# A change to a kernel

A Trainium2 kernel in raw Bass. Each change is traced through the code before it is run; then its result is given, and at the end why.

## The inputs

The reference program's inputs, by name, type and shape:

~~~text
x: float32 [6250, 256]
src: int32 [106250]
dst: int32 [106250]
edge_attr_256: float32 [106250, 256]
L0_gnn_Wq: float32 [256, 256]
L0_gnn_bq: float32 [256]
L0_gnn_Wk: float32 [256, 256]
L0_gnn_bk: float32 [256]
L0_gnn_Wv: float32 [256, 256]
L0_gnn_bv: float32 [256]
L0_gnn_We: float32 [256, 256]
L0_gnn_Ws: float32 [256, 256]
L0_gnn_bs: float32 [256]
L0_ffn_Wg: float32 [256, 8]
L0_ffn_bg: float32 [8]
L0_ffn_bias: float32 [8]
L0_ffn_W1: float32 [8, 256, 512]
L0_ffn_b1: float32 [8, 512]
L0_ffn_W2: float32 [8, 512, 256]
L0_ffn_b2: float32 [8, 256]
~~~

## The kernel

This version passes the check below. Parts that the changes do not touch are left out, as marked.

~~~python
from contextlib import ExitStack
import concourse.bass as bass
from concourse import mybir
F32 = mybir.dt.float32
I32 = mybir.dt.int32
ALU = mybir.AluOpType
ACT = mybir.ActivationFunctionType
AX_X = mybir.AxisListType.X
P = 128
H = 8
CH = 16
BIG = 1.0e30
PAD_DST = 1 << 20
LN_EPS = 1e-5
N_KV = 4
N_A = 4
N_W = 4
# ... lines 18 to 20 left out
def gnn_ffn(nc, x, src, dst, edge_attr, Wq, bq, Wk, bk, Wv, bv, We, Ws, bs, Wg, bg, gbias, W1, b1, W2, b2, out):
    N, D = x.shape
    E = edge_attr.shape[0]
    C = D // H
    KD = D // P
    NT = ceil_div(N, P)
    ET = ceil_div(E, P)
    NTAIL = N - (NT - 1) * P
    ETAIL = E - (ET - 1) * P
    NR = NT * P
    NCH = ceil_div(NT + ET - 1, CH)
    NCH += 1 - NCH % 2
    IT = NCH * CH
# ... lines 34 to 36 left out
    CP = C + 1
    UW = H * CP
# ... lines 39 to 42 left out
    with ExitStack() as ctx:
        def sb(name, shape, dt=F32, c=ctx):
            return c.enter_context(nc.sbuf_tensor(name, shape, dt))
        def sem(name, c=ctx):
            return c.enter_context(nc.semaphore(name))
        def counters(c, **credits):
            sems = {n: sem(n, c) for n in credits}
            def at(name, i):
                return i + (credits[name] + 1)
            def grant(eng, *names):
                for n in names:
                    eng.sem_inc(sems[n], credits[n])
            return sems, at, grant
        def dram(name, shape, dt=F32):
            return nc.dram_tensor(name, shape, dt, kind="Internal").ap()
# ... lines 58 to 61 left out
        kv_table = dram("kv_table", (NR, 2 * D))
# ... lines 63 to 67 left out
        iota_free = sb("iota_free", [P, P])
        iota_part = sb("iota_part", [P, 1])
        src_idx = sb("src_idx", [P, IT], I32)
        dst_loc = sb("dst_loc", [P, IT])
        mask = sb("mask", [P, IT])
        item_node_tile = sb("item_node_tile", [1, IT], I32)
        item_row = sb("item_row", [1, IT], I32)
        chunk_tile = sb("chunk_tile", [P, NCH])
        with ExitStack() as c1:
            def sb1(name, shape, dt=F32):
                return sb(name, shape, dt, c1)
            def ps1(name, shape):
                return c1.enter_context(nc.psum_tensor(name, shape, F32))
# ... lines 81 to 127 left out
            gathered = [sem(f"gathered_{n}", c1) for n in ("run", "src", "sel")]
# ... lines 129 to 140 left out
            def _(sp):
                with nc.allow_non_contiguous_dma(reason="the short tail row of the edge lists"):
# ... lines 143 to 157 left out
                    for b in range(IB):
                        n = rows_in(b)
                        sp.dma_start(run_table[b * P:b * P + n, :, :],
                                     run_f[0:n, b:b + 1, :].to_broadcast([n, H, P])).then_inc(run_written, 16)
                    sp.wait_ge(run_written, 16 * IB)
            @block.gpsimd
            def _(pool):
# ... lines 165 to 167 left out
                nc.gpsimd.tensor_copy(pad_run[:, :], last_dst[:, :].to_broadcast([1, P])).then_inc(pads_set, 1)
# ... lines 169 to 175 left out
                for rows, got, got_sem in ((run_rows, run_g, gathered[0]), (src_rows, src_g, gathered[1]),
                                           (sel_rows, sel_g, gathered[2])):
                    for b in range(IB):
                        n = rows_in(b)
                        nc.gpsimd.indirect_dma_start(
                            out=got[0:n, b, :], out_offset=None, in_=rows,
                            in_offset=bass.IndirectOffsetOnAxis(ap=t_idx[0:n, b:b + 1], axis=0)).then_inc(got_sem, 16)
            @block.vector
            def _(dve):
# ... lines 185 to 220 left out
                else:
                    dve.sem_inc(t_idx_ready, 1)
                if IB > nf:
                    v.tensor_scalar(t_idx[0:n, nf:IB], t_item[0:n, nf:IB], float(ET - 1), None, ALU.min).then_inc(t_idx_ready, 1)
                else:
                    dve.sem_inc(t_idx_ready, 1)
# ... lines 227 to 279 left out
        acc = sb("acc", [P, NT + 1, UW], F32, c_acc)
        def flat(ap):
            return ap.rearrange("p j d -> p (j d)")
        with ExitStack() as c2:
            def sb2(name, shape, dt=F32):
                return sb(name, shape, dt, c2)
            def ps2(name, shape):
                return c2.enter_context(nc.psum_tensor(name, shape, F32))
# ... lines 288 to 305 left out
            s, at, grant = counters(c2, loaded=0, ln_step=0, var_ready=0, sd_ready=0, xn_ready=0, xn_turned=2, xnT_ready=2,
# ... lines 307 to 317 left out
            def _(sp):
                for i, w in enumerate((Wq, Wk, Wv, Ws)):
                    sp.dma_start(w4[:, :, i * D:(i + 1) * D], w.rearrange("(k p) n -> p k n", p=P)).then_inc(s["loaded"], 16)
                for i, b in enumerate((bq, bk, bv, bs)):
                    sp.dma_start(b4[:, i * D:(i + 1) * D],
                                 b.rearrange("(o n) -> o n", o=1).to_broadcast([P, D])).then_inc(s["loaded"], 16)
# ... lines 324 to 326 left out
                def store(j, par):
                    sp.wait_ge(s["kv_out_ready"], at("kv_out_ready", j))
                    sp.dma_start(kv_table[bass.ds(j * P, P), :], kv_out[par][:, :]).then_inc(stored[par], 16)
                    sp.wait_ge(s["skip_out_ready"], at("skip_out_ready", j))
                    sp.dma_start(skip_table[bass.ds(j * P, P), :], skip_out[par][:, :]).then_inc(stored[par], 16)
# ... lines 332 to 335 left out
            def _(act):
                grant(act, "xnT_ready")
                act_pace = s["dve_pace"]
                def tile(j, par):
                    act.wait_ge(s["var_ready"], at("var_ready", j))
                    act.sem_inc(act_pace, 1)
# ... lines 342 to 347 left out
            def _(pe):
                grant(pe, "xn_turned", "projected")
# ... lines 350 to 368 left out
            def _(dve):
                v = nc.vector
                grant(dve, "q_out", "kv_out_ready", "skip_half")
# ... lines 372 to 374 left out
                def layernorm(j, par):
                    n = [0]
                    def then(ins):
# ... lines 378 to 380 left out
                        dve.sem_inc(s["dve_pace"], 1)
                    xj = flat(x_sb[:, :, :])[:, bass.ds(j * D, D)]
# ... lines 383 to 391 left out
                    assert n[0] == LN_STEPS
                    dve.wait_ge(s["xn_turned"], at("xn_turned", j - 2))
                    v.tensor_scalar(xn[par][:, :], xj, mv[:, 0:1], rstd[:, 0:1], ALU.subtract, ALU.mult).then_inc(s["xn_ready"], 1)
                def evacuate(j, par, first=False):
# ... lines 396 to 400 left out
                    v.tensor_tensor(flat(q_sb[:, :, :])[:, bass.ds(j * D, D)], ps_p[par][:, 0:D], b4[:, 0:D], ALU.add).then_inc(s["q_out"], 1)
                    dve.wait_ge(s["skip_half"], at("skip_half", j))
                    v.tensor_tensor(skip_out[par][:, :], skip_out[par][:, :], flat(x_sb[:, :, :])[:, bass.ds(j * D, D)],
# ... lines 404 to 409 left out
                pairs = (NT - 3) // 2
                with dve.Fori(0, pairs) as g:
# ... lines 412 to 415 left out
                for j in range(2 * pairs + 2, NT):
# ... lines 417 to 419 left out
        with ExitStack() as c3:
            def sb3(name, shape, dt=F32):
                return sb(name, shape, dt, c3)
            def ps3(name, shape):
                return c3.enter_context(nc.psum_tensor(name, shape, F32))
            KW = 2 * P + H
            we_sb = sb3("we_sb", [P, KD, D])
            a_ring = sb3("a_ring", [P, N_A, D])
            kv_ring = sb3("kv_ring", [P, N_KV, 2 * D])
            aT = [sb3(f"aT{i}", [P, D + P]) for i in range(2)]
            kq = [sb3(f"kq{i}", [P, D]) for i in range(2)]
            kqq = [sb3(f"kqq{i}", [P, D]) for i in range(2)]
            ve = sb3("ve", [P, 2, CH, UW])
            sel = sb3("sel", [P, 2, CH, P])
# ... lines 434 to 440 stand in the diff
            head_m = sb3("head_m", [P, 1], I32)
            pp8_i = sb3("pp8_i", [P, 1], I32)
            head = sb3("head", [P, 1])
            part8 = sb3("part8", [P, 1])
            am = sb3("am", [P, P])
            resets = sb3("resets", [P, P + 1])
            off_first = sb3("off_first", [P, P])
            off_last = sb3("off_last", [P, P])
            key_f = sb3("key_f", [P, 1])
            key_l = sb3("key_l", [P, 1])
            key_prev = sb3("key_prev", [P, 1])
# ... lines 452 to 454 left out
            diag_f = sb3("diag_f", [P, H])
# ... lines 456 to 464 left out
            node_key = sb3("node_key", [P, 1])
            pick = sb3("pick", [P, 1])
            unpick = sb3("unpick", [P, 1])
            carry = sb3("carry", [P, H])
            carry_d = sb3("carry_d", [P, H])
            carry_e = sb3("carry_e", [P, H])
            factor = sb3("factor", [P, H])
            ps_t = [ps3(f"ps_t3{i}", [P, 512]) for i in range(2)]
            ps_e = [ps3(f"ps_e{i}", [P, 512]) for i in range(2)]
            ps_u = [ps3(f"ps_u{i}", [P, 512]) for i in range(2)]
            ps_ak = ps3("ps_ak", [P, 512])
# ... lines 476 to 526 stand in the diff
                            sp.wait_ge(s["softmax_done"], at("softmax_done", c - 2))
                            sp.dma_start(run_c[par][:, :],
                                         run_table[bass.ds(c * CH, CH), :, :].rearrange("i h e -> (i h) e")).then_inc(run_loaded[par], 16)
                        row = sp.value_load(item_row[0:1, bass.ds(c * CH + i, 1)], min_val=0, max_val=E - P)
                        sp.wait_ge(s["a_turned"], at("a_turned", c * CH + (i - N_A)))
                        sp.dma_start(a_ring[:, i % N_A, :], edge_attr[bass.ds(row, P), :]).then_inc(a_loaded[i % N_A], 16)
                over_chunks(sp, load)
            @block.gpsimd
            def _(pool):
# ... lines 536 to 570 stand in the diff
                        elif kind == "softmax" and i == 4:
                            act.wait_ge(s["weighted"], at("weighted", (c - 2) * CH - 1))
                            act.sem_inc(s["act_pace"], 1)
# ... lines 574 to 583 stand in the diff
                grant(pe, "a_turned", "e_ready", "summed", "shifted_turned")
                pe.wait_ge(s["const_loaded"], 16)
                def turn(c, par, i):
                    pe.wait_ge(a_loaded[i % N_A], c * (16 * CH // N_A) + 16 * (i // N_A + 1))
                    pe.wait_ge(s["sel_ready"], at("sel_ready", c * CH + i))
                    pe.wait_ge(s["aT_ready"], at("aT_ready", c * CH + (i - 2)))
                    for k in range(KD):
                        t.transpose(ps_t[i % 2][:, k * P:(k + 1) * P], a_ring[:, i % N_A, k * P:(k + 1) * P], ident[:, :])
                    t.transpose(ps_t[i % 2][:, D:D + P], sel[:, par, i, :], ident[:, :]).then_inc(s["a_turned"], 1)
                def project(c, i):
                    n = pe.value_load(item_node_tile[0:1, bass.ds(c * CH + i, 1)], min_val=0, max_val=NT)
                    pe.wait_ge(s["aT_ready"], at("aT_ready", c * CH + i))
                    pe.wait_ge(s["ve_added"], at("ve_added", c * CH + (i - 2)))
                    pe.wait_ge(s["kq_ready"], at("kq_ready", c * CH + (i - 2)))
                    for k in range(KD):
                        t.matmul(ps_e[i % 2][:, 0:D], aT[i % 2][:, k * P:(k + 1) * P], we_sb[:, k, :], start=(k == 0), stop=(k == KD - 1))
# ... lines 600 to 611 stand in the diff
                            t.matmul(ps_k, ones[:, :], diag_k[:, :], start=True, stop=True)
                            pe.wait_ge(s["am_ready"], at("am_ready", c - 1))
                            t.transpose(ps_a, am[:, :], ident[:, :]).then_inc(s["am_turned"], 1)
                        elif kind == "softmax" and i == 1:
                            pe.wait_ge(s["r_ready"], at("r_ready", c - 1))
                            t.matmul(ps_r, ones[:, :], diag_r[:, :], start=True, stop=True).then_inc(s["max_spread"], 1)
                        elif kind == "softmax" and i == 3:
                            pe.wait_ge(s["f_ready"], at("f_ready", c - 1))
# ... lines 620 to 636 stand in the diff
                v.memset(max_prev[:, :], -BIG).then_inc(s["setup"], 1)
                v.memset(key_prev[:, :], -1.0).then_inc(s["setup"], 1)
                dve.wait_ge(s["iotas"], 2)
                v.tensor_scalar(head_m[:, :], head_i[:, :], H - 1, None, ALU.bitwise_and).then_inc(s["setup"], 1)
                v.tensor_copy(part8[:, :], pp8_i[:, :]).then_inc(s["setup"], 1)
# ... lines 642 to 649 stand in the diff
                                    ALU.add).then_inc(s["alpha_ready"], 1)
                def score(c, par, i):
                    e = ps_e[i % 2][:, 0:D]
                    kv = kv_ring[:, i % N_KV, :]
                    dve.wait_ge(s["e_ready"], at("e_ready", c * CH + i))
                    dve.wait_ge(kv_loaded[i % N_KV], c * (16 * CH // N_KV) + 16 * (i // N_KV + 1))
                    v.tensor_tensor(kq[i % 2][:, :], kv[:, 0:D], e, ALU.add).then_inc(s["ke_added"], 1)
                    v.tensor_tensor(by_head(ve[:, par, i, :], CP)[:, :, 0:C], by_head(kv[:, D:2 * D], C), by_head(e, C),
                                    ALU.add).then_inc(s["ve_added"], 1)
                    if i:
                        reduce(c, par, i - 1)
                    dve.wait_ge(s["ke_added"], at("ke_added", c * CH + i))
# ... lines 662 to 668 stand in the diff
                        n[0] += 1
                        ins.then_inc(s["sm_step"], 1)
                    def settle():
                        dve.wait_ge(s["sm_step"], (c - 1) * sum(SM) + (sum(SM[:part]) + n[0]))
                    run = run_c[1 - par]
                    if part == 0:
                        dve.wait_ge(s["alpha_ready"], at("alpha_ready", c * CH - 1))
                        v.scalar_tensor_tensor(out=by_head(am[:, :], H), in0=by_head(alpha[1 - par][:, :], H), scalar=SCALE,
                                               in1=mask[:, bass.ds((c - 1) * CH, CH)][:, :, None].to_broadcast([P, CH, H]),
                                               op0=ALU.mult, op1=ALU.add).then_inc(s["am_ready"], 1)
                        dve.wait_ge(run_loaded[1 - par], (c - (2 - par)) * 8 + 16)
                        step(v.tensor_scalar(key_f[:, :], run[:, 0:1], float(H), head[:, 0:1], ALU.mult, ALU.add))
                        step(v.tensor_scalar(key_l[:, :], run[:, P - 1:P], float(H), head[:, 0:1], ALU.mult, ALU.add))
                        step(v.tensor_tensor(resets[:, 1:P], run[:, 1:P], run[:, 0:P - 1], ALU.not_equal))
                        step(v.tensor_scalar(off_first[:, :], run[:, :], run[:, 0:1], -BIG, ALU.not_equal, ALU.mult))
                        step(v.tensor_scalar(off_last[:, :], run[:, :], run[:, P - 1:P], -BIG, ALU.not_equal, ALU.mult))
                        settle()
                        step(v.tensor_scalar(resets[:, 1:P], resets[:, 1:P], -BIG, None, ALU.mult))
                        step(v.tensor_scalar(diag_k[:, 0:P], ident[:, :], key_f[:, 0:1], None, ALU.mult))
                        step(v.tensor_scalar(diag_k[:, P:2 * P], ident[:, :], key_l[:, 0:1], None, ALU.mult))
                        v.tensor_scalar(diag_k[:, 2 * P:], ident[:, P - H:P], key_prev[:, 0:1], None, ALU.mult).then_inc(s["keyed"], 1)
                    elif part == 1:
                        dve.wait_ge(s["am_turned"], at("am_turned", c - 1))
                        settle()
                        step(v.tensor_tensor_scan(out=scan_f[:, :], data0=resets[:, 0:P], data1=ps_a, initial=-BIG, op0=ALU.add, op1=ALU.max))
                        settle()
                        step(v.tensor_tensor_scan(out=scan_b[:, ::-1], data0=resets[:, P:0:-1], data1=scan_f[:, ::-1], initial=-BIG,
                                                  op0=ALU.add, op1=ALU.max))
                        step(v.tensor_scalar(diag_r[:, P:2 * P], ident[:, :], scan_f[:, P - 1:P], None, ALU.mult))
                        step(v.tensor_scalar(diag_r[:, 2 * P:], ident[:, P - H:P], max_prev[:, 0:1], None, ALU.mult))
                        settle()
                        v.tensor_scalar(diag_r[:, 0:P], ident[:, :], scan_b[:, 0:1], None, ALU.mult).then_inc(s["r_ready"], 1)
                        step(v.tensor_scalar(not_f[:, :], ps_k, key_f[:, 0:1], -BIG, ALU.not_equal, ALU.mult))
                        step(v.tensor_scalar(not_l[:, :], ps_k, key_l[:, 0:1], -BIG, ALU.not_equal, ALU.mult))
                    elif part == 2:
                        step(v.tensor_copy(keys2[:, 0:1], ps_k[:, 0:1]))
                        step(v.tensor_copy(keys2[:, 1:2], ps_k[:, 2 * P:2 * P + 1]))
                        dve.wait_ge(s["max_spread"], at("max_spread", c - 1))
                        settle()
                        step(v.tensor_copy(carry[:, :], ps_r[:, 2 * P:]))
                        step(v.tensor_tensor(not_f[:, :], not_f[:, :], ps_r, ALU.add))
                        step(v.tensor_tensor(not_l[:, :], not_l[:, :], ps_r, ALU.add))
                        settle()
                        step(v.tensor_reduce(max_f[:, :], not_f[:, :], AX_X, ALU.max))
                        step(v.tensor_reduce(max_l[:, :], not_l[:, :], AX_X, ALU.max))
                        settle()
                        v.tensor_scalar(diag_f[:, :], ident[:, 0:H], max_f[:, 0:1], None, ALU.mult).then_inc(s["f_ready"], 1)
                    elif part == 3:
                        step(v.scalar_tensor_tensor(out=scan_b[:, :], in0=off_first[:, :], scalar=max_f[:, 0:1], in1=scan_b[:, :],
                                                    op0=ALU.add, op1=ALU.max))
                        step(v.tensor_tensor(same[:, :], keys2[:, 0:1], keys2[:, 1:2], ALU.is_equal))
                        step(v.tensor_scalar(node_key[:, :], chunk_tile[:, bass.ds(c - 1, 1)], float(P * H), part8[:, 0:1],
                                             ALU.mult, ALU.add))
                        settle()
                        step(v.scalar_tensor_tensor(out=off_last[:, :], in0=off_last[:, :], scalar=max_l[:, 0:1], in1=scan_b[:, :],
                                                    op0=ALU.add, op1=ALU.max))
                        step(v.tensor_scalar(pick[:, :], node_key[:, :], keys2[:, 0:1], same[:, 0:1], ALU.is_equal, ALU.mult))
                        step(v.tensor_copy(max_prev[:, :], max_l[:, :]))
                        step(v.tensor_copy(key_prev[:, :], key_l[:, :]))
                        settle()
                        dve.wait_ge(s["shifted_turned"], at("shifted_turned", c - 2))
                        v.tensor_tensor(shifted[:, :], ps_a, off_last[:, :], ALU.subtract).then_inc(s["shifted_ready"], 1)
                        step(v.tensor_scalar(unpick[:, :], pick[:, :], -1.0, 1.0, ALU.mult, ALU.add))
# ... lines 732 to 772 stand in the diff
            def sb4(name, shape, dt=F32):
                return sb(name, shape, dt, c4)
            wg_sb = sb4("wg_sb", [P, KD, NE])
            bg_sb = sb4("bg_sb", [P, NE])
            gb_sb = sb4("gb_sb", [P, NE])
            bias_sb = sb4("bias_sb", [P, NE])
            zeros = sb4("zeros", [P, 5 * D])
            skip = [sb4(f"skip{i}", [P, D]) for i in range(2)]
            den = sb4("den", [P, H])
            inv = sb4("inv", [P, H])
            att = sb4("att", [P, D])
# ... lines 784 to 796 left out
            s, at, grant = counters(c4, loaded=0, zero_set=0, zeroed=0, skip_free=2, ln_step=0, var_ready=0, sd_ready=0,
                                    xn_ready=0, xn_turned=2, xn_kept=2, xnT_ready=2, gated=2, logits_ready=2, act_pace=0, dve_pace=0,
# ... lines 799 to 801 left out
            def over_tiles4(eng, emit):
                with eng.Fori(0, NT // 2) as g:
                    emit(g * 2, 0)
                    emit(g * 2 + 1, 1)
                if NT % 2:
                    emit(NT - 1, 0)
# ... lines 808 to 810 left out
            def _(sp):
                sp.dma_start(wg_sb[:, :, :], Wg.rearrange("(k p) n -> p k n", p=P)).then_inc(s["loaded"], 16)
                sp.dma_start(bg_sb[:, :], bg.rearrange("(o n) -> o n", o=1).to_broadcast([P, NE])).then_inc(s["loaded"], 16)
                sp.dma_start(gb_sb[:, :], gbias.rearrange("(o n) -> o n", o=1).to_broadcast([P, NE])).then_inc(s["loaded"], 16)
                def load(j, par):
                    sp.wait_ge(s["skip_free"], at("skip_free", j - 2))
                    sp.dma_start(skip[par][:, :], skip_table[bass.ds(j * P, P), :]).then_inc(skip_loaded[par], 16)
# ... lines 818 to 825 left out
            def _(act):
                grant(act, "xnT_ready", "xn_kept")
                def tile(j, par):
                    act.wait_ge(s["var_ready"], at("var_ready", j))
                    act.sem_inc(s["act_pace"], 1)
                    nc.scalar.activation(sd[:, :], vp[:, :], ACT.Sqrt).then_inc(s["sd_ready"], 1)
                    act.wait_ge(s["xn_ready"], at("xn_ready", j))
                    nc.scalar.copy(flat(xn2[:, :, :])[:, bass.ds(j * UW, D)], xnc[par][:, :]).then_inc(s["xn_kept"], 1)
# ... lines 834 to 838 left out
            def _(pe):
                grant(pe, "gated", "xn_turned")
# ... lines 841 to 856 left out
            def _(dve):
                v = nc.vector
                grant(dve, "skip_free", "logits_ready")
# ... lines 860 to 863 left out
                def node_tile(j, par):
                    n = [0]
                    def then(ins):
# ... lines 867 to 869 left out
                        dve.sem_inc(s["dve_pace"], 1)
                    u = flat(acc[:, :, :])[:, bass.ds(j * UW, UW)].rearrange("p (h c) -> p h c", c=CP)
                    xj = flat(x1[:, :, :])[:, bass.ds(j * D, D)]
# ... lines 873 to 879 left out
                    dve.sem_inc(s["dve_pace"], 1)
# ... lines 881 to 904 left out
        with ExitStack() as c5:
# ... lines 906 to 954 left out
            def _(dve):
# ... lines 956 to 966 left out
                dve.sem_inc(diff_ready, 1)
# ... lines 968 to 1009 left out
        with ExitStack() as c6:
# ... lines 1011 to 1013 left out
            def _(pool):
                for j in range(NT):
                    for k in range(TOP):
                        nc.gpsimd.indirect_dma_start(
                            out=sorted_x, out_offset=bass.IndirectOffsetOnAxis(ap=slot_i[:, k, j:j + 1], axis=0),
                            in_=xn2[:, j, 0:D], in_offset=None).then_inc(scattered, 16)
                pool.wait_ge(scattered, 16 * NT * TOP)
        c_acc.close()
        with ExitStack() as c7:
# ... lines 1023 to 1037 left out
            s, at, grant = counters(c7, loaded=0, x_turned=2, tT_ready=2, h_summed=2, hid_ready=2, h_turned=2, hT_ready=2,
# ... lines 1039 to 1049 left out
            def _(sp):
                def load(b, par):
                    sp.wait_ge(s["x_turned"], at("x_turned", b - 2))
                    sp.dma_start(t_in[par][:, :], sorted_x[bass.ds(b * P, P), :]).then_inc(x_loaded[par], 16)
# ... lines 1054 to 1060 left out
                sp.dma_start(b1_sb[:, :], b1.rearrange("(o e) f -> o (e f)", o=1).to_broadcast([P, NE * F])).then_inc(s["loaded"], 16)
                sp.dma_start(b2_sb[:, :], b2.rearrange("(o e) f -> o (e f)", o=1).to_broadcast([P, NE * D])).then_inc(s["loaded"], 16)
# ... lines 1063 to 1066 left out
            def _(act):
                grant(act, "tT_ready", "hT_ready")
                def emit(b, par):
                    act.wait_ge(s["x_turned"], at("x_turned", b))
                    act.wait_ge(s["h_summed"], at("h_summed", b - 2))
                    nc.scalar.copy(tT[par][:, :], ps_t[par][:, 0:D]).then_inc(s["tT_ready"], 1)
                    act.wait_ge(s["h_turned"], at("h_turned", b))
                    act.sem_inc(s["act_pace"], 1)
                    act.wait_ge(s["y_summed"], at("y_summed", b - 2))
                    act.sem_inc(s["act_pace"], 1)
                    nc.scalar.activation(hT[par][:, :], ps_ht[par][:, :], ACT.Relu).then_inc(s["hT_ready"], 1)
                    act.wait_ge(s["y_ready"], at("y_ready", b))
                    act.dma_start(sorted_y[bass.ds(b * P, P), :], y[par][:, :]).then_inc(y_stored[par], 16)
# ... lines 1080 to 1083 left out
            def _(pe):
                t = nc.tensor
                grant(pe, "x_turned", "h_summed", "h_turned", "y_summed")
                def emit(b, par):
                    pe.wait_ge(x_loaded[par], (b - par) * 8 + 16)
                    pe.wait_ge(s["tT_ready"], at("tT_ready", b - 2))
                    for k in range(KD):
                        last = t.transpose(ps_t[par][:, k * P:(k + 1) * P], t_in[par][:, k * P:(k + 1) * P], ident[:, :])
                    last.then_inc(s["x_turned"], 1)
                    if isinstance(b, int):
                        pe.wait_ge(s["loaded"], 16 * (KD + KF + 2))
                    ex = pe.value_load(block_expert[0:1, bass.ds(b, 1)], min_val=0, max_val=NE - 1)
                    pe.wait_ge(s["tT_ready"], at("tT_ready", b))
                    pe.wait_ge(s["hid_ready"], at("hid_ready", b - 2))
                    for k in range(KD):
                        last = t.matmul(ps_h[par][:, :], tT[par][:, k * P:(k + 1) * P], w1_sb[:, k, bass.ds(ex * F, F)],
                                        start=(k == 0), stop=(k == KD - 1))
                    last.then_inc(s["h_summed"], 1)
                    pe.wait_ge(s["hid_ready"], at("hid_ready", b))
                    pe.wait_ge(s["hT_ready"], at("hT_ready", b - 2))
                    for k in range(KF):
                        last = t.transpose(ps_ht[par][:, k * P:(k + 1) * P], hid[par][:, k * P:(k + 1) * P], ident[:, :])
                    last.then_inc(s["h_turned"], 1)
                    pe.wait_ge(s["hT_ready"], at("hT_ready", b))
                    pe.wait_ge(s["y_ready"], at("y_ready", b - 2))
                    for k in range(KF):
                        last = t.matmul(ps_y[par][:, 0:D], hT[par][:, k * P:(k + 1) * P], w2_sb[:, k, bass.ds(ex * D, D)],
                                        start=(k == 0), stop=(k == KF - 1))
                    last.then_inc(s["y_summed"], 1)
                over_blocks(pe, emit)
            @block.vector
            def _(dve):
                v = nc.vector
                grant(dve, "hid_ready", "y_ready")
                dve.sem_inc(y_stored[0], 16)
                dve.sem_inc(y_stored[1], 16)
                def emit(b, par):
                    if isinstance(b, int):
                        dve.wait_ge(s["loaded"], 16 * (KD + KF + 2))
                    ex = dve.value_load(block_expert[0:1, bass.ds(b, 1)], min_val=0, max_val=NE - 1)
                    dve.wait_ge(s["h_summed"], at("h_summed", b))
                    dve.wait_ge(s["h_turned"], at("h_turned", b - 2))
                    v.tensor_tensor(hid[par][:, :], ps_h[par][:, :], b1_sb[:, bass.ds(ex * F, F)], ALU.add).then_inc(s["hid_ready"], 1)
                    dve.wait_ge(s["y_summed"], at("y_summed", b))
                    dve.wait_ge(y_stored[par], (b - par) * 8 + 16)
                    v.tensor_tensor(y[par][:, :], ps_y[par][:, 0:D], b2_sb[:, bass.ds(ex * D, D)], ALU.add).then_inc(s["y_ready"], 1)
                over_blocks(dve, emit)
        with ExitStack() as c8:
            NG = 4
# ... lines 1133 to 1137 left out
            summed = sem("out_summed", c8)
# ... lines 1139 to 1141 left out
            def _(pool):
                for j in range(NT):
                    if j >= NG:
                        pool.wait_ge(summed, j - NG + 1)
                    for k in range(TOP):
                        nc.gpsimd.indirect_dma_start(
                            out=got[k][j % NG][:, :], out_offset=None, in_=sorted_y,
                            in_offset=bass.IndirectOffsetOnAxis(ap=slot_i[:, k, j:j + 1], axis=0)).then_inc(g_loaded[j % NG], 16)
            @block.vector
            def _(dve):
                for j in range(NT):
# ... lines 1153 to 1158 left out
                    nc.vector.scalar_tensor_tensor(out=o[j % NG][:, :], in0=got[1][j % NG][:, :], scalar=gate_w[:, 1, j:j + 1],
                                                   in1=half[j % 2][:, :], op0=ALU.mult, op1=ALU.add).then_inc(summed, 1)
            @block.sync
            def _(sp):
                for j in range(NT):
                    n = P if j < NT - 1 else NTAIL
                    sp.wait_ge(summed, j + 1)
# ... lines 1166 to 1171 left out
def kernel(**inputs):
# ... lines 1173 to 1178 left out
    for name in _INS:
        a = _np.ascontiguousarray(inputs[name])
        arrays[f"in_{name}"] = a
        args.append(nc.dram_tensor(f"in_{name}", a.shape, _mybir.dt.from_np(a.dtype), kind="ExternalInput").ap())
    n, d = inputs["x"].shape
    args.append(nc.dram_tensor("out_0", (n, d), F32, kind="ExternalOutput").ap())
# ... lines 1185 to 1187 left out
~~~

## The check

Each version is built for the chip and then run in the instruction-level simulator with its race detector on. The run must end, and the outputs must be finite and agree with the reference within bounds. A version can fail by a data race, a semaphore race, a deadlock, NaN or inf, wrong values, a read of memory that it has not written, or a refusal by the build. The simulator fills memory that was never written with NaN and refuses most reads of bytes that still belong to an earlier tile.

## Change 1, to the kernel above

~~~diff
--- before.py
+++ after.py
@@ -434,7 +434,7 @@
             alpha = [sb3(f"alpha{i}", [P, P]) for i in range(2)]
             w_ring = sb3("w_ring", [P, N_W, UW])
             idx_c = sb3("idx_c", [P, 2, CH], I32)
-            loc_c = sb3("loc_c", [P, 2, CH])
+            apart = [sb3(f"apart{i}", [P, P]) for i in range(2)]
             run_c = [sb3(f"run_c{i}", [P, P]) for i in range(2)]
             ea = [sb3(f"ea{i}", [P, P]) for i in range(2)]
             head_i = sb3("head_i", [P, 1], I32)
@@ -476,51 +476,55 @@
             ps_rx = ps3("ps_rx", [P, 512])
             ps_a, ps_k = ps_ak[:, 0:P], ps_ak[:, P:P + KW]
             ps_r, ps_x, ps_f = ps_rx[:, 0:KW], ps_rx[:, KW:KW + P], ps_rx[:, KW + P:KW + P + H]
-            s, at, grant = counters(c3, a_turned=N_A, aT_ready=2, e_ready=2, ke_added=N_KV, ve_added=N_KV, kq_ready=2,
-                                    alpha_ready=0, sel_ready=0, weighted=2 * CH, summed=2 * CH, acc_added=2,
-                                    idx_copied=0, loc_copied=0, am_ready=0, am_turned=0, keyed=0, r_ready=0,
-                                    max_spread=0, f_ready=0, shifted_ready=0, shifted_turned=1, ea_ready=1,
-                                    carry_ready=0, carry_exp=0, softmax_done=2,
+            s, at, grant = counters(c3, a_turned=N_A, aT_ready=2, e_ready=2, ke_added=0, ve_added=N_KV, kq_ready=2,
+                                    alpha_ready=0, apart_ready=0, sel_ready=0, weighted=2 * CH, summed=2 * CH, acc_added=2,
+                                    idx_copied=0, am_ready=0, am_turned=0, keyed=0, r_ready=0,
+                                    max_spread=0, f_ready=0, shifted_ready=0, shifted_turned=1, ea_ready=0, rescaled=2,
+                                    carry_ready=0, carry_exp=0, factor_ready=0, softmax_done=2,
                                     const_loaded=0, iotas=0, setup=0, sm_step=0,
-                                    act_pace=0, pool_pace=0)
+                                    act_pace=0, pool_pace=0, softmax_pace=0)
             a_loaded = [sem(f"a_loaded{i}", c3) for i in range(N_A)]
             kv_loaded = [sem(f"kv_loaded{i}", c3) for i in range(N_KV)]
             run_loaded = [sem(f"run_loaded{i}", c3) for i in range(2)]
             block = c3.enter_context(nc.Block())
-            FIRST_SUM = 5
-            def beside(i):
-                if i < 4:
-                    return [("softmax", i)]
-                if i < FIRST_SUM:
-                    return []
-                n = CH - FIRST_SUM
-                summed_at = [range((k - FIRST_SUM) * CH // n, (k - FIRST_SUM + 1) * CH // n) for k in range(CH)]
-                out = [("softmax", 4)] if i == FIRST_SUM else []
-                out += [("weigh", m) for m in summed_at[i]]
-                if i > FIRST_SUM:
-                    out += [("add", m) for m in summed_at[i - 1]]
-                if i == CH - 1:
-                    out += [("add", m) for m in summed_at[i]]
+            FIRST_WEIGH = 8
+            LAG = dict(weigh=FIRST_WEIGH + N_KV,
+                       sum=FIRST_WEIGH + 2,
+                       add=FIRST_WEIGH + 3)
+            assert max(LAG.values()) < CH
+            SM = [8, 6, 7, 8, 0]
+            PARTS = 6
+            def plan(scores=True, softmax=True, new=True, old=True, soft_lag=0, what=None):
+                out = []
+                for i in range(CH):
+                    if scores:
+                        out.append(("score", i, 0))
+                    if softmax and 0 <= i - soft_lag < PARTS:
+                        out.append(("softmax", i - soft_lag, 1))
+                    k = i - LAG.get(what, 0)
+                    if what and k >= 0 and new:
+                        out.append((what, k, 1))
+                    elif what and k < 0 and old:
+                        out.append((what, k + CH, 2))
                 return out
-            def plan(scores, rest, lag=0):
-                out = []
-                for i in range(CH + lag):
-                    if scores and i < CH:
-                        out.append(("score", i))
-                    if rest and i >= lag:
-                        out += beside(i - lag)
-                return out
-            def over_chunks(eng, emit, lag=0):
-                emit(0, 0, plan(True, False))
-                with eng.Fori(0, (NCH - 1) // 2) as g:
-                    emit(g * 2 + 1, 1, plan(True, True, lag))
-                    emit(g * 2 + 2, 0, plan(True, True, lag))
-                emit(NCH, NCH % 2, plan(False, True))
+            def by_head(ap, width):
+                return ap.rearrange("p (h c) -> p h c", c=width)
+            def over_chunks(eng, emit, **kw):
+                emit(0, 0, plan(softmax=False, new=False, old=False, **kw))
+                emit(1, 1, plan(old=False, **kw))
+                pairs = (NCH - 2) // 2
+                with eng.Fori(0, pairs) as g:
+                    emit(g * 2 + 2, 0, plan(**kw))
+                    emit(g * 2 + 3, 1, plan(**kw))
+                for c in range(2 + 2 * pairs, NCH):
+                    emit(c, c % 2, plan(**kw))
+                emit(NCH, NCH % 2, plan(scores=False, **kw))
+                emit(NCH + 1, (NCH + 1) % 2, plan(scores=False, softmax=False, new=False, **kw))
             @block.sync
             def _(sp):
                 sp.dma_start(we_sb[:, :, :], We.rearrange("(k p) n -> p k n", p=P)).then_inc(s["const_loaded"], 16)
                 def load(c, par, steps):
-                    for kind, i in steps:
+                    for kind, i, back in steps:
                         if kind != "score":
                             continue
                         if i == 0:
@@ -536,35 +540,55 @@
                 g = nc.gpsimd
                 g.iota(pp8_i[:, :], [[1, 1]], base=0, channel_multiplier=H).then_inc(s["iotas"], 1)
                 g.iota(head_i[:, :], [[1, 1]], base=0, channel_multiplier=1).then_inc(s["iotas"], 1)
-                def gather(c, par, steps):
-                    for kind, i in steps:
-                        if kind != "score":
-                            continue
-                        if i == 0:
-                            g.tensor_copy(idx_c[:, par, :], src_idx[:, bass.ds(c * CH, CH)]).then_inc(s["idx_copied"], 1)
-                            g.tensor_copy(loc_c[:, par, :], dst_loc[:, bass.ds(c * CH, CH)]).then_inc(s["loc_copied"], 1)
-                            pool.wait_ge(s["idx_copied"], at("idx_copied", c))
-                            pool.sem_inc(s["pool_pace"], 1)
-                            pool.wait_ge(s["loc_copied"], at("loc_copied", c))
-                            pool.sem_inc(s["pool_pace"], 1)
-                        pool.wait_ge(s["summed"], at("summed", c * CH + (i - 2 * CH)))
+                def gather(c, par, i):
+                    if i == 0:
+                        g.tensor_copy(idx_c[:, par, :], src_idx[:, bass.ds(c * CH, CH)]).then_inc(s["idx_copied"], 1)
+                        pool.wait_ge(s["idx_copied"], at("idx_copied", c))
                         pool.sem_inc(s["pool_pace"], 1)
-                        g.tensor_scalar(sel[:, par, i, :], iota_free[:, :], loc_c[:, par, i:i + 1], None,
-                                        ALU.is_equal).then_inc(s["sel_ready"], 1)
-                        pool.wait_ge(s["ve_added"], at("ve_added", c * CH + (i - N_KV)))
+                    pool.wait_ge(s["ve_added"], at("ve_added", c * CH + (i - N_KV)))
+                    pool.sem_inc(s["pool_pace"], 1)
+                    g.indirect_dma_start(out=kv_ring[:, i % N_KV, :], out_offset=None, in_=kv_table,
+                                         in_offset=bass.IndirectOffsetOnAxis(ap=idx_c[:, par, i:i + 1], axis=0)
+                                         ).then_inc(kv_loaded[i % N_KV], 16)
+                def weigh(c, par, i):
+                    m = c * CH + i
+                    if i == 0:
+                        pool.wait_ge(s["ea_ready"], at("ea_ready", c))
                         pool.sem_inc(s["pool_pace"], 1)
-                        pool.wait_ge(s["ke_added"], at("ke_added", c * CH + (i - N_KV)))
-                        pool.sem_inc(s["pool_pace"], 1)
-                        g.indirect_dma_start(out=kv_ring[:, i % N_KV, :], out_offset=None, in_=kv_table,
-                                             in_offset=bass.IndirectOffsetOnAxis(ap=idx_c[:, par, i:i + 1], axis=0)
-                                             ).then_inc(kv_loaded[i % N_KV], 16)
-                over_chunks(pool, gather)
+                    pool.wait_ge(s["summed"], at("summed", m - N_W))
+                    g.tensor_tensor(by_head(w_ring[:, i % N_W, :], CP), by_head(ve[:, par, i, :], CP),
+                                    ea[par][:, i * H:(i + 1) * H][:, :, None].to_broadcast([P, H, CP]),
+                                    ALU.mult).then_inc(s["weighted"], 1)
+                def emit(c, par, steps):
+                    for kind, i, back in steps:
+                        if kind == "score":
+                            gather(c, par, i)
+                        elif kind == "weigh":
+                            weigh(c - back, (par + back) % 2, i)
+                over_chunks(pool, emit, what="weigh")
             @block.scalar
             def _(act):
-                grant(act, "aT_ready", "ea_ready")
+                grant(act, "aT_ready")
+                def select(c, par, i):
+                    act.wait_ge(s["summed"], at("summed", c * CH + (i - 2 * CH)))
+                    act.sem_inc(s["act_pace"], 1)
+                    nc.scalar.activation(apart[i % 2][:, :], iota_free[:, :], ACT.Abs, scale=-1.0,
+                                         bias=dst_loc[:, bass.ds(c * CH + i, 1)]).then_inc(s["apart_ready"], 1)
+                    act.wait_ge(s["apart_ready"], at("apart_ready", c * CH + i))
+                    act.sem_inc(s["act_pace"], 1)
+                    nc.scalar.activation(sel[:, par, i, :], apart[i % 2][:, :], ACT.Relu, scale=-1.0,
+                                         bias=1.0).then_inc(s["sel_ready"], 1)
+                AHEAD = 2
                 def emit(c, par, steps):
-                    for kind, i in steps:
+                    for kind, i, back in steps:
                         if kind == "score":
+                            if isinstance(c, int) and c == 0 and i == 0:
+                                for k in range(AHEAD):
+                                    select(c, par, k)
+                            if i + AHEAD < CH:
+                                select(c, par, i + AHEAD)
+                            elif not (isinstance(c, int) and c == NCH - 1):
+                                select(c + 1, 1 - par, i + AHEAD - CH)
                             act.wait_ge(s["a_turned"], at("a_turned", c * CH + i))
                             act.wait_ge(s["e_ready"], at("e_ready", c * CH + (i - 2)))
                             nc.scalar.copy(aT[i % 2][:, :], ps_t[i % 2][:, 0:D + P]).then_inc(s["aT_ready"], 1)
@@ -574,10 +598,11 @@
                             act.wait_ge(s["shifted_turned"], at("shifted_turned", c - 1))
                             act.sem_inc(s["act_pace"], 1)
                             nc.scalar.activation(ea[1 - par][:, :], ps_x, ACT.Exp).then_inc(s["ea_ready"], 1)
+                        elif kind == "softmax" and i == 5:
                             act.wait_ge(s["carry_ready"], at("carry_ready", c - 1))
                             act.sem_inc(s["act_pace"], 1)
                             nc.scalar.activation(carry_e[:, :], carry_d[:, :], ACT.Exp).then_inc(s["carry_exp"], 1)
-                over_chunks(act, emit)
+                over_chunks(act, emit, soft_lag=2)
             @block.tensor
             def _(pe):
                 t = nc.tensor
@@ -600,12 +625,14 @@
                     t.matmul(ps_e[i % 2][:, D:2 * D], aT[i % 2][:, D:D + P], flat(q_sb[:, :, :])[:, bass.ds(n * D, D)],
                              start=True, stop=True).then_inc(s["e_ready"], 1)
                 def emit(c, par, steps):
-                    for kind, i in steps:
+                    for kind, i, back in steps:
                         if kind == "score":
-                            if i == 0:
+                            if isinstance(c, int) and c == 0 and i == 0:
                                 turn(c, par, 0)
                             if i + 1 < CH:
                                 turn(c, par, i + 1)
+                            elif not (isinstance(c, int) and c == NCH - 1):
+                                turn(c + 1, 1 - par, 0)
                             project(c, i)
                         elif kind == "softmax" and i == 0:
                             pe.wait_ge(s["keyed"], at("keyed", c - 1))
@@ -620,17 +647,17 @@
                             t.matmul(ps_f, ones[:, :], diag_f[:, :], start=True, stop=True)
                             pe.wait_ge(s["shifted_ready"], at("shifted_ready", c - 1))
                             t.transpose(ps_x, shifted[:, :], ident[:, :]).then_inc(s["shifted_turned"], 1)
-                        elif kind == "weigh":
-                            m = (c - 1) * CH + i
+                        elif kind == "sum":
+                            m = (c - back) * CH + i
                             pe.wait_ge(s["weighted"], at("weighted", m))
                             pe.wait_ge(s["acc_added"], at("acc_added", m - 2))
-                            t.matmul(ps_u[i % 2][:, 0:UW], sel[:, 1 - par, i, :], w_ring[:, i % N_W, :],
+                            t.matmul(ps_u[i % 2][:, 0:UW], sel[:, (par + back) % 2, i, :], w_ring[:, i % N_W, :],
                                      start=True, stop=True).then_inc(s["summed"], 1)
-                over_chunks(pe, emit, lag=1)
+                over_chunks(pe, emit, what="sum", soft_lag=2)
             @block.vector
             def _(dve):
                 v = nc.vector
-                grant(dve, "ke_added", "ve_added", "kq_ready", "weighted", "acc_added", "softmax_done")
+                grant(dve, "ve_added", "kq_ready", "acc_added", "rescaled", "softmax_done")
                 v.memset(acc[:, :, :], 0.0).then_inc(s["setup"], 1)
                 v.memset(ve[:, :, :, :], 1.0).then_inc(s["setup"], 1)
                 v.memset(resets[:, :], 0.0).then_inc(s["setup"], 1)
@@ -642,8 +669,6 @@
                 dve.wait_ge(s["setup"], 7)
                 v.tensor_copy(head[:, :], head_m[:, :]).then_inc(s["setup"], 1)
                 dve.wait_ge(s["setup"], 8)
-                def by_head(ap, width):
-                    return ap.rearrange("p (h c) -> p h c", c=width)
                 def reduce(c, par, i):
                     dve.wait_ge(s["kq_ready"], at("kq_ready", c * CH + i))
                     v.tensor_reduce(alpha[par][:, i * H:(i + 1) * H], by_head(kqq[i % 2][:, :], C), AX_X,
@@ -662,7 +687,6 @@
                     v.tensor_tensor(kqq[i % 2][:, :], kq[i % 2][:, :], ps_e[i % 2][:, D:2 * D], ALU.mult).then_inc(s["kq_ready"], 1)
                     if i == CH - 1:
                         reduce(c, par, i)
-                SM = [8, 6, 7, 8, 2]
                 def softmax(c, par, part):
                     n = [0]
                     def step(ins):
@@ -732,41 +756,36 @@
                     else:
                         dve.wait_ge(s["ea_ready"], at("ea_ready", c - 1))
                         v.tensor_tensor(carry_d[:, :], carry[:, :], ps_f, ALU.subtract).then_inc(s["carry_ready"], 1)
-                        dve.wait_ge(s["carry_exp"], at("carry_exp", c - 1))
-                        step(v.tensor_scalar(factor[:, :], carry_e[:, :], pick[:, 0:1], unpick[:, 0:1], ALU.mult, ALU.add))
-                        n0 = dve.value_load(item_node_tile[0:1, bass.ds((c - 1) * CH, 1)], min_val=0, max_val=NT)
-                        a = by_head(flat(acc[:, :, :])[:, bass.ds(n0 * UW, UW)], CP)
-                        settle()
-                        dve.wait_ge(s["acc_added"], at("acc_added", (c - 1) * CH - 1))
-                        step(v.tensor_tensor(a, a, factor[:, :, None].to_broadcast([P, H, CP]), ALU.mult))
-                        settle()
                         dve.sem_inc(s["softmax_done"], 1)
                     assert n[0] == SM[part], (part, n[0])
-                def weigh(c, par, i):
-                    m = (c - 1) * CH + i
-                    dve.wait_ge(s["ea_ready"], at("ea_ready", c - 1))
-                    dve.wait_ge(s["summed"], at("summed", m - N_W))
-                    v.tensor_tensor(by_head(w_ring[:, i % N_W, :], CP), by_head(ve[:, 1 - par, i, :], CP),
-                                    ea[1 - par][:, i * H:(i + 1) * H][:, :, None].to_broadcast([P, H, CP]),
-                                    ALU.mult).then_inc(s["weighted"], 1)
+                def rescale(c):
+                    dve.wait_ge(s["carry_exp"], at("carry_exp", c))
+                    v.tensor_scalar(factor[:, :], carry_e[:, :], pick[:, 0:1], unpick[:, 0:1], ALU.mult, ALU.add).then_inc(s["factor_ready"], 1)
+                    n0 = dve.value_load(item_node_tile[0:1, bass.ds(c * CH, 1)], min_val=0, max_val=NT)
+                    a = by_head(flat(acc[:, :, :])[:, bass.ds(n0 * UW, UW)], CP)
+                    dve.wait_ge(s["factor_ready"], at("factor_ready", c))
+                    dve.wait_ge(s["acc_added"], at("acc_added", c * CH - 1))
+                    v.tensor_tensor(a, a, factor[:, :, None].to_broadcast([P, H, CP]), ALU.mult).then_inc(s["rescaled"], 1)
+                    dve.wait_ge(s["rescaled"], at("rescaled", c))
+                    dve.sem_inc(s["softmax_pace"], 1)
                 def add(c, i):
-                    m = (c - 1) * CH + i
+                    m = c * CH + i
                     n = dve.value_load(item_node_tile[0:1, bass.ds(m, 1)], min_val=0, max_val=NT)
                     a = flat(acc[:, :, :])[:, bass.ds(n * UW, UW)]
                     dve.wait_ge(s["summed"], at("summed", m))
                     dve.wait_ge(s["acc_added"], at("acc_added", m - 1))
                     v.tensor_tensor(a, a, ps_u[i % 2][:, 0:UW], ALU.add).then_inc(s["acc_added"], 1)
                 def emit(c, par, steps):
-                    for kind, i in steps:
+                    for kind, i, back in steps:
                         if kind == "score":
                             score(c, par, i)
-                        elif kind == "softmax":
+                        elif kind == "softmax" and i < len(SM):
                             softmax(c, par, i)
-                        elif kind == "weigh":
-                            weigh(c, par, i)
-                        else:
-                            add(c, i)
-                over_chunks(dve, emit)
+                        elif kind == "add":
+                            if i == 0:
+                                rescale(c - back)
+                            add(c - back, i)
+                over_chunks(dve, emit, what="add")
         x1 = q_sb
         xn2 = acc
         with ExitStack() as c4:
~~~

### Trace

**Step 1. The diff, in order.**
- `loc_c` goes; `apart` (two [P, P] fp32 tiles, 1024 bytes per partition) arrives.
- `counters`: `ke_added` 4 to 0, `ea_ready` 1 to 0; new `apart_ready`, `rescaled=2`, `factor_ready`, `softmax_pace`; `loc_copied` goes; `weighted=2 * CH` stays.
- `beside` goes; `plan` now gives triples with `back`, `LAG` is weigh 12, sum 10, add 11. `over_chunks` peels chunks 0 and 1 and drains with NCH and NCH+1.
- Pool: the `sel` build and the `ke_added` wait leave; `weigh` (reads `ve`, `ea`, writes `w_ring`, increments `weighted`) arrives.
- Scalar: `select` writes `apart` and `sel`; its grant loses `ea_ready`; `carry_e` moves to part 5.
- Tensor: `turn` crosses the chunk edge; `sum` uses `back`.
- Vector: its grant loses `ke_added` and `weighted`, gains `rescaled`; `weigh` leaves; `rescale` is split from softmax part 4.

**Step 2. Space and operands.** Growth is 1024 - 128 = 896 bytes per partition. The total cannot be formed, since declarations are left out. The Pool `tensor_tensor` has `w_ring`, `ve` and `ea` as operands, all SBUF, so the rule that GpSimd cannot touch PSUM is kept. `bias=dst_loc[...]` is a [P, 1] pointer operand, legal for an ACTIVATE. `by_head` moves above `over_chunks`, ahead of both users.

**Step 3. The plan.** For `what="weigh"` in chunk 1, `old=False`: i=0 to 11 give nothing and i=12 to 15 give items 0 to 3 with back 1. In chunk 2, i=0 to 11 give k+16 = 4 to 15 with back 2, so chunk 0; i=12 gives item 0 of chunk 1. Item order is unbroken. At the end NCH finishes chunk NCH-2 and starts NCH-1, and NCH+1 gives items 4 to 15 of NCH-1. With NCH=5, `pairs` is 1: chunks 2 and 3 in the loop, 4 alone, then 5 and 6. For the sel parity, chunk c-back has parity `(par + back) % 2`, which is right.

**Step 4. The removed `ke_added` wait.** Could the gather overwrite `kv_ring` while `kq` still reads it? The `ke_added` add is issued before the `ve_added` add on Vector, a strict FIFO queue by the Trainium skill's PSUM page. The part 0 code likewise has Tensor wait on `keyed` alone for three writes of `diag_k`, which leans on the same order. `ve_added` at c*CH+i-4 therefore covers both reads. `ke_added` now has credit 0 and no grant, and its remaining wait in `score` asks m+1 after m+1 increments. Consistent.

**Step 5. `select`.** Chunk 0 selects items 0 and 1 first, then i+2 at each score; i=14 and 15 select items 0 and 1 of the next chunk, guarded at NCH-1. Relu(1 - |dst - iota|) is 1 on equality and 0 at integer distance at least 1. The Abs result is waited through `apart_ready` at m+1 before Relu reads it. Slot reuse waits `summed` at m-32, target m+1 with 32 granted by Tensor. At chunk c step i, sum has already reached item i+6 of chunk c-2, past the item i+2 needed. No cycle here.

**Step 6. Credits against grants, name by name.** `at` returns i + credits + 1, so every nonzero credit must be granted by some engine.
- Tensor grants `a_turned`, `e_ready`, `summed`, `shifted_turned`.
- Scalar grants `aT_ready`.
- Vector grants `ve_added`, `kq_ready`, `acc_added`, `rescaled`, `softmax_done`.
- Pool opens with `g = nc.gpsimd` and the two iotas; it grants nothing.
- Sync opens with the `we_sb` load; it grants nothing.

Nonzero credits are those of `a_turned`, `aT_ready`, `e_ready`, `ve_added`, `kq_ready`, `weighted`, `summed`, `acc_added`, `shifted_turned`, `rescaled`, `softmax_done`. All are granted except `weighted`, with credit 32. Could a left-out line grant it? Inside this phase the only omitted lines stand among the tile declarations (452 to 454, 456 to 464), before `counters` makes the semaphore; the block bodies are complete between the listing and the diff. The deleted name in the Vector grant was its only grant.

**Step 7. First use of `weighted`.** Scalar, chunk 1, softmax part 4, at i=6 through `soft_lag=2`: `act.wait_ge(s["weighted"], at("weighted", (c - 2) * CH - 1))`. The index is -17, the target -17 + 33 = 16. With the grant it would stand at 32 and pass; now the semaphore is 0. The only increment is Pool's `weigh`, whose first call in chunk 1 at i=12 does `pool.wait_ge(s["ea_ready"], at("ea_ready", c))` with c=0, target 1. `ea_ready` is incremented only by the Exp that follows Scalar's wait. Scalar waits for 16 `weighted`, Pool waits for 1 `ea_ready`: a closed cycle.

**Step 8. Could Tensor slip it?** Tensor's first sum waits `weighted` at 0, target 33, while even the first item's real increment makes 1. It stalls too, and each wait is 32 too high for the whole phase. Vector part 4 waits on `ea_ready` as well and stops, so nothing frees the cycle.

**Step 9. Remaining places.** `ea_ready` with credit 0 and no grant is consistent: `at("ea_ready", c - 1)` is c after c Exps. `rescaled` has 2 granted and target c+3 after c+1 increments. `carry_d` is rewritten at part 4 of the next trip, after `rescale` waited on `carry_exp`. `ea[1 - par]` reuse is meant to be covered by the very wait of Step 7. `factor_ready` has credit 0 and matches. Before the stall, `ps_f` is read only after `ea_ready`, which keeps Scalar's read of `ps_x` in that bank apart. No earlier race is seen.

**Step 10. Weighing.** The missing grant of 32 on `weighted` stops chunk 1 on every schedule, with no dependence on timing or data. No build rule or unordered access was found before it. The forecast is a hang in the edge phase, with Scalar, Pool, Tensor and Vector waiting on each other.

Verdict before the run: it deadlocks (chance of passing: 2 in 100).

### Result

The version deadlocked.

~~~text
DeadlockException: Deadlock detected!
simulate(): machine quiescent with 6 timeline(s) still parked — deadlock:
  Core 0: PL waits for DVE, DVE waits for ACT, ACT waits for PL.
  The program has branches, so an instruction said to be still to come may never run.
  Core 0: PL is stuck at I-2264 (EventSemaphore, just before kernel.py:550): ve_added (Sem139) is 25 and must be >= 26. DVE I-6948 (TensorTensor, kernel.py:682) would add 1, but comes 4 instructions after I-6943, where DVE is stuck; 58 more instructions would add to it.
  Core 0: DVE is stuck at I-6943 (TensorTensor, kernel.py:758): ea_ready (Sem156) is 0 and must be >= 1. ACT I-3104 (Activation, kernel.py:600) would add 1, but comes 3 instructions after I-3101, where ACT is stuck; 4 more instructions would add to it.
  Core 0: ACT is stuck at I-3101 (EventSemaphore, just before kernel.py:600): weighted (Sem144) is 0 and must be >= 16. PL I-2286 (TensorTensor, kernel.py:559) would add 1, but comes 13 instructions after I-2264, where PL is stuck; 79 more instructions would add to it.
  Core 0: PE is stuck at I-4545 (EventSemaphore, just before kernel.py:624): aT_ready (Sem136) is 25 and must be >= 26. ACT I-3113 (TensorCopy, kernel.py:594) would add 1, but comes 9 instructions after I-3101, where ACT is stuck; 56 more instructions would add to it.
  Core 0: SP is stuck at I-11812 (FusedRegOps, just before kernel.py:536): a_turned (Sem135) is 29 and must be >= 30. PE I-4560 (Matmult, kernel.py:617) would add 1, but comes 8 instructions after I-4545, where PE is stuck; 54 more instructions would add to it.
~~~

## Trying a fix

Steps 6 and 7 found this. The message's weighted at 0 against 16 is the target -17 + 33, and Pool, Vector and Scalar close the cycle over ve_added, ea_ready and weighted. Pool, which now increments weighted, has to grant its 32; no other credit lacks a grant.

~~~diff
--- before.py
+++ after.py
@@ -539,4 +539,5 @@
             def _(pool):
                 g = nc.gpsimd
+                grant(pool, "weighted")
                 g.iota(pp8_i[:, :], [[1, 1]], base=0, channel_multiplier=H).then_inc(s["iotas"], 1)
                 g.iota(head_i[:, :], [[1, 1]], base=0, channel_multiplier=1).then_inc(s["iotas"], 1)
~~~

With 32 granted, Scalar's target 16 passes and the first Exp frees Vector and Pool. Tensor's target 33 then needs exactly the first product. Grant and later increments come from one engine, so no foreign increment can fill a count. In later chunks the waits appear to close no cycle: Pool's reads of ve and ea are covered through summed and weighted. No space is added. The remaining risk is a hidden fault after the first softmax. Chance of passing: 88 in 100.

The patched version passed the check.

The run confirms that the hang is gone and that no fault hidden behind it stops the simulator; the patched version was not run on a chip. The patch cures the fault: it restores the missing 32 credits on the engine that now increments `weighted`. It adds no wait and gives up no overlap and no part of the change. The code shows no other place with the same slip.

## Why change 1 failed

`at` adds the credit that `counters` sets to every target, so an engine has to grant each nonzero credit. That rule comes from the code's own arithmetic. Before the change, Vector both ran `weigh` and granted `weighted`, so its waits started from the full credit. A chip would hang too: these are plain semaphore waits that nothing can meet, a cause of hangs that the Trainium skill's page "Debugging Trainium Hangs" names (not run).

The trace in hindsight. The forecast was right, by the true cause. Step 6 decided it, and the target worked out in Step 7 holds.

Step 7 is false in "Pool waits for 1 `ea_ready`": Pool stops earlier, in the gather of item 9 of chunk 1, at `ve_added`, and Vector links it to Scalar. Step 8 is false in "Tensor's first sum waits `weighted` at 0, target 33 ... It stalls too": Tensor stops at `project` of item 7, on `aT_ready`, and never reaches that sum. Step 10 is false in "Scalar, Pool, Tensor and Vector waiting on each other": the cycle has three members, and Tensor only waits behind Scalar.

The pass of the patched version settles, for the simulator, the removed `ke_added` wait and the moved `select`. No deciding step rested on left-out lines.

To carry over. When the producer of a credited semaphore moves to another engine, check that an engine still grants its credit, as the new producer does here: list every nonzero credit in `counters` against all `grant` calls, then compute the first wait. To name where each engine parks, walk its steps in order up to that point.
